# A change to a kernel

A Trainium2 kernel in raw Bass. Each change is traced through the code before it is run; then its result is given, and at the end why.

## The inputs

The reference program's inputs, by name, type and shape:

~~~text
x: float32 [8, 256, 512]
ctx_2048: float32 [8, 256, 512]
mask_BxSxS2_ff0: float32 [8, 256, 256]
g_xattn: float32 [1]
g_ffn: float32 [1]
L0_xattn_wq: float32 [512, 512]
L0_xattn_bq: float32 [512]
L0_xattn_wk: float32 [512, 512]
L0_xattn_bk: float32 [512]
L0_xattn_wv: float32 [512, 512]
L0_xattn_bv: float32 [512]
L0_xattn_wo: float32 [512, 512]
L0_xattn_bo: float32 [512]
L0_ffn_w_gate: float32 [1408, 512]
L0_ffn_w_up: float32 [1408, 512]
L0_ffn_w_down: float32 [512, 1408]
L0_ffn_up_reorder_index: int32 [512]
L0_ffn_down_reorder_index: int32 [1408]
~~~

## The kernel

This version passes the check below. Parts that the changes do not touch are left out, as marked.

~~~python
from contextlib import ExitStack
import concourse.bass as bass
from concourse import mybir
F32 = mybir.dt.float32
BF16 = mybir.dt.bfloat16
FP16 = mybir.dt.float16
ALU = mybir.AluOpType
ACT = mybir.ActivationFunctionType
AX = mybir.AxisListType
P = 128
ROUND = 1.5 * 2.0**23
TWO20 = 2.0**20
M_LEAST = 2.0**14 * (1 + 2.0**-5)
# ... lines 14 to 17 left out
def need(eng, sem, count):
    if isinstance(count, int) and count <= 0:
        return
    eng.wait_ge(sem, count)
def need_alone(eng, passed, *waits):
    counts = [n if isinstance(n, int) else eng.to_reg(n) for _, n in waits]
    eng.wait_ge(*passed)
    for (sem, _), n in zip(waits, counts):
        need(eng, sem, n)
def build(nc, x, ctx_in, mask, g_xattn, g_ffn, wq, bq, wk, bk, wv, bv, wo, bo,
          w_gate, w_up, w_down, up_index, down_index, out):
    NB, N, C = x.shape
    L = ctx_in.shape[1]
    I = w_gate.shape[0]
    H = 16
    Dh = C // H
    NT = N // P
    CC = C // P
    IC = I // P
    LC = L // P
    HG = H // 4
    ISD = float(Dh) ** -0.5
    assert (NT, CC, LC, Dh, HG, SLOTS) == (2, 4, 2, 32, 4, H) and N == L == 256 and IC * P == I
    CHUNKS = [(0, 512), (512, 512), (1024, I - 1024)]
    NCH = len(CHUNKS)
    W_UNITS = 2 * IC + CC
    JOBS_W = 2 * IC + CC * NCH
    JOBS = NT + NT * NCH
    REP = 16 * 16
    assert JOBS_W % 2 == 0 and JOBS % 2 == 0
    with ExitStack() as stack:
# ... lines 49 to 52 left out
        wqT = sb("wqT", [P, CC, C], BF16)
        woT = sb("woT", [P, CC, C], BF16)
        wkT = sb("wkT", [P, CC, C])
        wvT = sb("wvT", [P, CC, C])
# ... lines 57 to 59 left out
        wo_scale = sb("wo_scale", [P, C])
        bo_row = sb("bo_row", [P, C])
        bv_row = sb("bv_row", [P, C])
# ... lines 63 to 76 left out
        index = sb("index", [P, IC], mybir.dt.int32)
        ident = sb("ident", [P, P])
        ident_h = sb("ident_h", [P, P], BF16)
# ... lines 80 to 83 left out
        c_in = sb("c_in", [P, NT, C])
        mask_sb = sb("mask_sb", [P, 2, NT, L])
        x_plus = sb("x_plus", [P, 2, NT, C])
        xq = sb("xq", [P, NT, C], BF16)
        turned = sb("turned", [P, IC * P], BF16)
# ... lines 89 to 94 left out
        v_sb = sb("v_sb", [P, 2, LC, C])
# ... lines 96 to 105 left out
        oT = sb("oT", [P, HG, N])
        rows = sb("rows", [P, NT, C])
        os_ = sb("os", [P, 3, NT])
        x2 = sb("x2", [P, NT, C])
# ... lines 110 to 113 left out
        x2s = sb("x2s", [P, 5, NT])
        x2T = sb("x2T", [P, CC, N], BF16)
        gate = sb("gate", [P, 2, 512])
        up = sb("up", [P, 2, 512])
        th = sb("th", [P, 512])
        t_sb = sb("t_sb", [P, NT, I])
        ts_ = sb("ts", [P, 4, NT])
# ... lines 121 to 127 stand in the diff
        y2 = qf[:, :, :].rearrange("p a b -> p (a b)")
        diag_w = th[:, 0:2 * P].rearrange("p (a b) -> p a b", a=2)
        up_h = up[:, :, :].rearrange("p a b -> p (a b)").bitcast(BF16)
        bank = [stack.enter_context(nc.psum_tensor(f"bank_{n}", [P, 512], F32))
                for n in ("s0", "s1", "t0", "t1", "o", "a", "g", "u")]
# ... lines 133 to 153 stand in the diff
            if w < 2 * IC:
# ... lines 155 to 161 stand in the diff
            width, j0 = unit_of(w)[3:]
            return [(j0 + k, off, n) for k, (off, n) in enumerate([(0, C)] if width == C else CHUNKS)]
# ... lines 164 to 167 left out
        def _(sp):
# ... lines 169 to 175 left out
            sp.wait_ge(s["wq_loaded"], 16)
            def step(b, par, A):
                if not A:
# ... lines 179 to 185 stand in the diff
                if isinstance(b, int) and b == 0:
                    sp.wait_ge(s["w8_ints"], 2)
                    sp.wait_ge(s["pro_turned"], 8)
# ... lines 189 to 203 left out
        def _(pool):
# ... lines 205 to 214 left out
            pool.wait_ge(s["pow_const"], 1)
# ... lines 216 to 229 stand in the diff
                B2 = b - 2
                for slot in range(SLOTS):
                    if A and slot == 0:
                        need_alone(pool, (s["pow_const"], 1), (s["x_moments"], b + 1))
# ... lines 234 to 244 stand in the diff
                        pool.tensor_tensor(rstd2[:, :], ve2[:, :], neg_half[:, :], ALU.pow).then_inc(s["x2_var"], 1)
                    if A and slot == 4:
                        if isinstance(b, int) and b == 0:
# ... lines 248 to 253 left out
                    if D and 6 <= slot < 6 + NT * NCH:
# ... lines 255 to 260 left out
                        pool.tensor_tensor(up[:, c % 2, 0:w], gate[:, c % 2, 0:w], up[:, c % 2, 0:w], ALU.mult).then_inc(s["gu_ready"], 1)
                    if D and slot in (13, 15):
                        t = (slot - 13) // 2
# ... lines 264 to 281 stand in the diff
                    pool.wait_ge(s["stored"], 16 * (b - 1))
                    pool.sem_inc(s["x2_free"], 1)
# ... lines 284 to 291 left out
        def _(act):
# ... lines 293 to 318 left out
            def step(b, par, A, NEW, OLD, D, W):
                B2 = b - 2
                def at_most(v, cap):
                    return min(v, cap) if isinstance(v, int) else v
                def mag_t(t, chunks):
                    act.wait_ge(s["t_scaled"], 8 * B2 + 4 * t + 4)
                    for k in chunks:
# ... lines 326 to 329 left out
                        act.activation(t_sb[:, t, off:off + w], t_sb[:, t, off:off + w], ACT.Copy,
                                       scale=ts_[:, 2, t:t + 1]).then_inc(s["mag_ready"], 1)
                def mag_x2(t):
                    act.wait_ge(s["x2_scaled"], 5 * B2 + 5)
                    act.wait_ge(s["q8_ready"], JOBS_W + JOBS * B2 + t - 1)
# ... lines 335 to 355 stand in the diff
                        need(act, s["q_stacked"], REP * b)
                        for o in range(2):
                            ins = act.activation(hi[:, 2 * hf + o, :], k_bank(W, hf)[:, o * L:(o + 1) * L], ACT.Identity,
                                                 bias=bk_col[:, 2 * hf + o:2 * hf + o + 1])
# ... lines 360 to 364 left out
                    if D and slot in (12, 14):
# ... lines 366 to 369 left out
                        else:
                            act.wait_ge(s["d_ps"], 1 + 2 * B2 + 1)
                        act.activation(turned[:, 8 * P:IC * P], half(U_BANK)[:, 0:(IC - 8) * P], ACT.Copy).then_inc(s["tT_out_act"], 1)
                    if D and slot in (10, 12):
# ... lines 374 to 391 stand in the diff
                        h = slot - LEAD if slot >= LEAD else slot + 4
                        hb = par if slot >= LEAD else 1 - par
# ... lines 394 to 408 left out
                    if OLD and slot % 4 == 1:
                        g = slot // 4
# ... lines 411 to 416 stand in the diff
                            act.wait_ge(s["tT_ps"], 1 + 2 * B2)
# ... lines 418 to 420 left out
                    if A and slot == 3:
                        act.wait_ge(s["x_scaled"], 5 * b + 5)
                        for t in range(NT):
# ... lines 424 to 431 stand in the diff
                        act.wait_ge(s["k_stacked"], REP * (b + 1))
# ... lines 433 to 470 left out
        def _(pe):
# ... lines 472 to 505 left out
            def step(b, par, A, NEW, OLD, D, W):
                B2 = b - 2
                def score(slot):
# ... lines 509 to 511 left out
                    need(pe, s["masked"], n - 1)
                    for t in range(NT):
# ... lines 514 to 519 stand in the diff
                    if NEW and slot == LEAD:
# ... lines 521 to 525 left out
                    if NEW if slot > LEAD else OLD:
                        pe.wait_ge(s["exped"], n)
                        need(pe, s["turned_out"], n - 2)
                        for lc in range(LC):
                            for t in range(NT):
# ... lines 531 to 536 stand in the diff
                        if g == 0:
                            pe.wait_ge(s["v_ready"], 2 * b)
# ... lines 539 to 541 left out
                        for lc in range(LC):
                            for j in range(4):
                                ins = pe.matmul(O_BANK[32 * j:32 * j + 32, 0:N],
# ... lines 545 to 573 stand in the diff
                        need(pe, s["sx_ready"], b)
# ... lines 575 to 589 left out
                    if A and slot in (2, 3):
# ... lines 591 to 595 left out
                        else:
                            pe.wait_ge(s["y_scaled"], 2 * (b - 1))
# ... lines 598 to 623 stand in the diff
                            for t in range(NT):
# ... lines 625 to 658 stand in the diff
                        if c6 == 0:
                            pe.wait_ge(s["x2T_ready"], b - 1)
                            if A:
                                pe.wait_ge(s["k_lo"], 2 * b + 2)
                        for bk_, wT, free, done in ((G_BANK, wgT, "g_ready", "g_ps"), (U_BANK, wuT, "u_ready", "u_ps")):
                            pe.wait_ge(s[free], 1 + 6 * B2 + c6)
                            for c in range(CC):
# ... lines 666 to 671 stand in the diff
                        if t == 0:
                            pe.wait_ge(s["g_ready"], 1 + 6 * (b - 1))
# ... lines 674 to 710 left out
        def _(dve):
# ... lines 712 to 746 left out
            for n, raw in enumerate((kk[:, 1], qq[:, 0])):
                dve.wait_ge(s["w8_rounded"], n + 1)
                dve.tensor_scalar((rows if n == 0 else x2)[:, :, :].rearrange("p t c -> p (t c)").bitcast(BF16),
# ... lines 750 to 760 stand in the diff
                    return min(v, cap) if isinstance(v, int) else v
                def q_scale(hf):
# ... lines 763 to 776 left out
                def q_low(hf):
                    dve.wait_ge(s["q_hi"], 2 * b + hf + 1)
                    for o in range(2):
                        c = 2 * hf + o
                        ins = dve.scalar_tensor_tensor(lo[:, c, :], qf[:, o, :], bq_col[:, c:c + 1], hi[:, c, :], ALU.add,
                                                       ALU.subtract)
                    ins.then_inc(s["q_lo"], 1)
                def v_out(lt):
# ... lines 785 to 810 stand in the diff
                    if NEW if slot >= LEAD else OLD:
                        hb = par if slot >= LEAD else 1 - par
                        masks = [(s["mask_loaded"], 16 * (b + 1))] if slot == LEAD else []
                        need_alone(dve, (s["consts"], 3), (s["scored"], n + 1), (s["turned_ps"], n - 1), *masks)
                        for t in range(NT):
                            ins = dve.tensor_tensor_reduce(prob[:, hp, t, :], S_BANK[hp][:, t * L:(t + 1) * L], mask_sb[:, hb, t, :],
                                                           -1.0, 3.4e38, ALU.add, ALU.min, neg_max[:, hp, t:t + 1])
                        ins.then_inc(s["masked"], 1)
# ... lines 819 to 841 stand in the diff
                        dve.tensor_scalar(turned[:, 0:2 * N], A_BANK[:, :], ROUND, None, ALU.subtract).then_inc(s["xT_out_dve"], 1)
                    if A and slot == 7:
# ... lines 844 to 853 left out
                    if OLD and slot in (14, 15):
                        t = slot - 14
                        if t == 0:
                            dve.wait_ge(s["exped"], 16 * b)
                            dve.reciprocal(rinv[:, :], row_sum[:, 1 - par, :]).then_inc(s["sums_inv"], 1)
# ... lines 859 to 865 stand in the diff
                    if OLD and slot == 15:
                        dve.wait_ge(s["o_scaled"], 4 * b - 2)
                        dve.tensor_scalar(os_[:, 1, :], os_[:, 0, :], 1.0 / 127.0, EPS_Q, ALU.mult, ALU.max).then_inc(s["o_scaled"], 1)
                        dve.wait_ge(s["o_scaled"], 4 * b - 1)
                        dve.reciprocal(os_[:, 2, :], os_[:, 1, :]).then_inc(s["o_scaled"], 1)
                    if D and 6 <= slot < 6 + NT * NCH:
                        c = slot - 6
                        t, (off, w) = c // NCH, CHUNKS[c % NCH]
                        dve.wait_ge(s["g_ps"], 6 * B2 + c + 1)
                        dve.wait_ge(s["t_ready"], 1 + 6 * B2 + max(c - 1, 0))
# ... lines 876 to 890 stand in the diff
                            dve.wait_ge(s["wf_scaled"], k0 + 1)
                            dve.tensor_scalar(wf_s[:, p2:p2 + 1], wf_max[:, p2:p2 + 1], 1.0 / 448.0, None, ALU.mult).then_inc(s["wf_scaled"], 1)
# ... lines 893 to 906 left out
                    if A and slot == 0:
# ... lines 908 to 914 left out
# ... lines 915 to 920 stand in the diff
# ... lines 921 to 927 left out
# ... lines 928 to 934 stand in the diff
                        ins.then_inc(s["x2_stats"], 1)
                        need_alone(dve, (s["consts"], 3), (s["x2_stats"], b - 1))
# ... lines 937 to 942 stand in the diff
                        ins.then_inc(s["x2_centred"], 1)
                        dve.wait_ge(s["x2_centred"], b - 1)
                        dve.tensor_reduce(x2s[:, 0, :], rows[:, :, :], AX.X, ALU.max, apply_absolute_value=True).then_inc(s["x2_scaled"], 1)
                        dve.wait_ge(s["x2_scaled"], 5 * B2 + 1)
                        dve.tensor_scalar(x2s[:, 1, :], x2s[:, 0, :], 1.0 / 448.0, None, ALU.mult).then_inc(s["x2_scaled"], 1)
# ... lines 948 to 950 left out
                        dve.tensor_scalar(x2s[:, 3, :], x2s[:, 2, :], TWO20, None, ALU.mult).then_inc(s["x2_scaled"], 1)
                        dve.wait_ge(s["x2_var"], 2 * (b - 1))
                        dve.tensor_tensor(x2s[:, 4, :], x2s[:, 1, :], rstd2[:, :], ALU.mult).then_inc(s["x2_scaled"], 1)
# ... lines 954 to 961 left out
                    if A and slot == 4:
                        need(dve, s["sx_ps"], b)
                        for t in range(NT):
# ... lines 965 to 974 stand in the diff
                        t_to_fp8(1, (0, 1) if slot == 12 else (2,))
                    if D and slot == 5 + NT * NCH:
# ... lines 977 to 984 stand in the diff
                        k0 = 8 * B2 + 4 * t
                        dve.tensor_reduce(ts_[:, 0, t:t + 1], t_sb[:, t, :], AX.X, ALU.max, apply_absolute_value=True).then_inc(s["t_scaled"], 1)
                        dve.wait_ge(s["t_scaled"], k0 + 1)
                        dve.tensor_scalar(ts_[:, 1, t:t + 1], ts_[:, 0, t:t + 1], 1.0 / 448.0, None, ALU.mult).then_inc(s["t_scaled"], 1)
                        dve.wait_ge(s["t_scaled"], k0 + 2)
# ... lines 990 to 995 stand in the diff
                        if t == 0:
                            dve.wait_ge(s["q_hi"], at_most(2 * (b + 1), 2 * NB))
# ... lines 998 to 1030 left out
~~~

## The check

Each version is built for the chip and then run in the instruction-level simulator with its race detector on. The run must end, and the outputs must be finite and agree with the reference within bounds. A version can fail by a data race, a semaphore race, a deadlock, NaN or inf, wrong values, a read of memory that it has not written, or a refusal by the build. The simulator fills memory that was never written with NaN and refuses most reads of bytes that still belong to an earlier tile.

## Change 1, to the kernel above

~~~diff
--- before.py
+++ after.py
@@ -121,7 +121,6 @@
         mag = sb("mag", [P, 2, 512])
         q8 = sb("q8", [P, NT * I], BF16)
         centred = q8[:, 0:2 * NT * C].bitcast(F32).rearrange("p (t c) -> p t c", t=NT)
-        ctxT = t_sb[:, 1, 0:CC * L].rearrange("p (c l) -> p c l", c=CC)
         neg_mean = xs[:, 5, :]
         xT = turned[:, 0:CC * N].rearrange("p (c n) -> p c n", c=CC)
         tT = turned[:, :].rearrange("p (c n) -> p c n", c=IC)
@@ -133,21 +132,22 @@
         S_BANK, T_BANK, O_BANK, A_BANK, G_BANK, U_BANK = bank[0:2], bank[2:4], bank[4], bank[5], bank[6], bank[7]
         def half(bk_):
             return bk_[:, :].bitcast(BF16)
-        names = """x_loaded ctx_loaded mask_loaded small_loaded row_loaded wq_loaded wk_loaded wv_loaded wo_loaded wf_loaded_0 wf_loaded_1 index_loaded
+        names = """x_loaded ctx_loaded mask_loaded small_loaded row_loaded wq_loaded wk_loaded wv_loaded wo_loaded wf_loaded_0 wf_loaded_1
+        wf_loaded_2 wf_loaded_3 index_loaded
         consts_zero consts pow_const bias_ready tanh_ready w8_scaled w8_rounded w8_ints pro_turned pro_out_act pro_out_dve
         wo_diag wo_bc wo_scale_ready wf_scaled wf_diag wf_turned wf_out_dve wf_out_act
         x_stats x_moments x_neg_mean x_var x_centred x_plus_ready x_scaled x_rounded xT_ps xT_out_dve xT_out_act x_diag sx_ps
         sx_ready ctxT_ps ctxT_ready k_ps k_hi k_lo q_ps q_scaled q_hi q_lo k_stacked q_stacked v_ps v_ready
         scored masked exped turned_ps turned_out pv_done oT_ready sums_inv
         o_ps o_normed o_scaled o_rounded oqT_ps oq_out_dve oq_out_act y_ps y_scaled x2_ready x2_stats x2_moments x2_var
-        x2_centred x2_scaled mag_ready mag_floored sum_ready q8_ready x2T_ps x2T_ready g_ps u_ps g_ready u_ready tanh_done
+        x2_centred x2_scaled mag_ready mag_floored pool_sum_ready sum_ready q8_ready x2T_ps x2T_ready g_ps u_ps g_ready u_ready tanh_done
         u_scaled gu_ready t_ready t_scaled tT_ps tT_out_dve tT_out_act d_ps y2_ready out_ready x2_free stored""".split()
         s = {n: sem(n) for n in names}
         block = stack.enter_context(nc.Block())
+        def ctxT(c):
+            return c_in[:, c % 2, (c // 2) * L:(c // 2 + 1) * L]
         def k_bank(W, hf):
             return A_BANK if W or hf == 0 else G_BANK
-        def v_bank(W, lt):
-            return A_BANK if W or lt == 1 else U_BANK
         def unit_of(w):
             if w < IC:
                 return wgT, wg_scale, w, C, w
@@ -155,7 +155,7 @@
                 return wuT, wu_scale, w - IC, C, w
             return wdT, wd_scale, w - 2 * IC, I, 2 * IC + NCH * (w - 2 * IC)
         def unit_raw(w):
-            return gate[:, w % 2, :] if w < 2 * IC else t_sb[:, 0, :]
+            return (gate, x2)[w % 4 // 2][:, w % 2, :] if w < 2 * IC else t_sb[:, w % 2, :]
         def unit_q(w):
             return up_h[:, (w % 2) * 1024:(w % 2) * 1024 + C] if w < 2 * IC else up_h[:, 0:I]
         def unit_jobs(w):
@@ -179,7 +179,7 @@
                     return
                 need_alone(sp, (s["wq_loaded"], 16), (s["x_plus_ready"], b), (s["x_centred"], b))
                 sp.dma_start(x_in[:, :, :], x[bass.ds(b, 1)].rearrange("o (t p) c -> p (o t) c", p=P)).then_inc(s["x_loaded"], 16)
-                need_alone(sp, (s["wq_loaded"], 16), (s["ctxT_ps"], 2 * b))
+                need_alone(sp, (s["wq_loaded"], 16), (s["v_ps"], 2 * b))
                 sp.dma_start(c_in[:, :, :], ctx_in[bass.ds(b, 1)].rearrange("o (t p) c -> p (o t) c", p=P)).then_inc(s["ctx_loaded"], 16)
                 need_alone(sp, (s["wq_loaded"], 16), (s["masked"], 16 * (b - 1)))
                 sp.dma_start(mask_sb[:, par, :, :], mask[bass.ds(b, 1)].rearrange("o (t p) l -> p (o t) l", p=P)).then_inc(s["mask_loaded"], 16)
@@ -216,14 +216,17 @@
             pool.wait_ge(s["index_loaded"], 16)
             def load_unit(w):
                 if w < 2 * IC:
-                    need(pool, s["q8_ready"], w - 1)
+                    need(pool, s["q8_ready"], w - 3)
+                    if w in (2, 3):
+                        pool.wait_ge(s["pro_turned"], 12)
                     src = w_gate if w < IC else w_up
                     c = w % IC
-                    pool.indirect_dma_start(unit_raw(w), None, src, bass.IndirectOffsetOnAxis(ap=index[:, c:c + 1], axis=0)).then_inc(s[f"wf_loaded_{w % 2}"], 16)
+                    pool.indirect_dma_start(unit_raw(w), None, src, bass.IndirectOffsetOnAxis(ap=index[:, c:c + 1], axis=0)).then_inc(s[f"wf_loaded_{w % 4}"], 16)
                 else:
-                    need(pool, s["q8_ready"], unit_of(w)[4] if w > 2 * IC else w - 1)
+                    if w >= 2 * IC + 2:
+                        pool.wait_ge(s["q8_ready"], unit_of(w - 1)[4])
                     r = w - 2 * IC
-                    pool.dma_start(unit_raw(w), w_down[r * P:(r + 1) * P, :]).then_inc(s[f"wf_loaded_{w % 2}"], 16)
+                    pool.dma_start(unit_raw(w), w_down[r * P:(r + 1) * P, :]).then_inc(s[f"wf_loaded_{w % 4}"], 16)
             load_unit(0)
             load_unit(1)
             def step(b, par, A, OLD, D, W):
@@ -234,11 +237,11 @@
                         pool.tensor_scalar(ve[:, :], mv[:, :, 1], EPS_LN, None, ALU.add).then_inc(s["x_var"], 1)
                         pool.wait_ge(s["x_var"], 2 * b + 1)
                         pool.tensor_tensor(rstd[:, :], ve[:, :], neg_half[:, :], ALU.pow).then_inc(s["x_var"], 1)
-                    if D and slot == 2:
+                    if D and slot == 1:
                         for t in range(NT):
                             pool.wait_ge(s["y_scaled"], 2 * B2 + t + 1)
                             pool.tensor_tensor(x2[:, t, :], x2[:, t, :], x_plus[:, par, t, :], ALU.add).then_inc(s["x2_ready"], 1)
-                    if D and slot == 3:
+                    if D and slot == 2:
                         need_alone(pool, (s["pow_const"], 1), (s["x2_moments"], b - 1))
                         pool.tensor_scalar(ve2[:, :], mv2[:, :, 1], EPS_LN, None, ALU.add).then_inc(s["x2_var"], 1)
                         pool.wait_ge(s["x2_var"], 2 * B2 + 1)
@@ -264,18 +267,21 @@
                         pool.wait_ge(s["y2_ready"], 1 + 2 * B2 + t + 1)
                         pool.tensor_tensor(x2[:, t, :], x2[:, t, :], y2, ALU.add).then_inc(s["out_ready"], 1)
                     for u in W and wf_steps(b, slot) or []:
-                        if 1 <= u <= 2 * IC:
+                        if u + 2 < 2 * IC + 2:
+                            load_unit(u + 2)
+                        elif u + 1 < W_UNITS:
+                            load_unit(u + 1)
+                        if 2 <= u <= 2 * IC and u % 2 == 0:
                             v = u - 1
                             need(pool, s["wf_turned"], v - 1)
                             pool.wait_ge(s["mag_ready"], v + 1)
                             m, raw = mag[:, v % 2, :], unit_raw(v)
                             pool.tensor_scalar(m, m, M_LEAST, None, ALU.max).then_inc(s["mag_floored"], 1)
-                            pool.wait_ge(s["mag_floored"], v + 1)
-                            pool.tensor_tensor(raw, m, raw, ALU.add).then_inc(s["sum_ready"], 1)
-                            pool.wait_ge(s["sum_ready"], v + 1)
+                            pool.wait_ge(s["mag_floored"], v // 2 + 1)
+                            pool.tensor_tensor(raw, m, raw, ALU.add).then_inc(s["pool_sum_ready"], 1)
+                            pool.wait_ge(s["pool_sum_ready"], v // 2 + 1)
+                            pool.wait_ge(s["q8_ready"], v)
                             pool.tensor_tensor(unit_q(v), m, raw, ALU.subtract).then_inc(s["q8_ready"], 1)
-                        if 2 <= u + 1 < W_UNITS:
-                            load_unit(u + 1)
                 if D:
                     pool.wait_ge(s["out_ready"], 1 + 2 * (b - 1))
                     pool.dma_start(out[bass.ds(b - 2, 1)].rearrange("o (t p) c -> p (o t) c", p=P), x2[:, :, :]).then_inc(s["stored"], 16)
@@ -335,21 +341,13 @@
                     act.activation(mag[:, t, :], rows[:, t, :], ACT.Abs, scale=x2s[:, 3, t:t + 1])
                     act.activation(rows[:, t, :], rows[:, t, :], ACT.Copy, scale=x2s[:, 2, t:t + 1]).then_inc(s["mag_ready"], 1)
                 for slot in range(SLOTS):
-                    if D and slot == 1:
-                        act.wait_ge(s["oqT_ps"], b - 1)
-                        act.wait_ge(s["d_ps"], 1 + 2 * B2)
-                        act.activation(turned[:, 2 * N:4 * N], U_BANK[:, :], ACT.Identity, bias=-ROUND).then_inc(s["oq_out_act"], 1)
                     if A and slot in (1, 2):
                         hf = slot - 1
                         act.wait_ge(s["ctxT_ps"], 2 * b + hf + 1)
-                        if hf == 0:
-                            need(act, s["v_ps"], 2 * b)
-                            if not (isinstance(b, int) and b < 2):
-                                act.wait_ge(s["q8_ready"], JOBS_W + JOBS * B2)
-                        act.activation(ctxT[:, 2 * hf:2 * hf + 2, :], A_BANK[:, :].rearrange("p (c l) -> p c l", c=2),
+                        act.activation(c_in[:, :, hf * L:(hf + 1) * L], A_BANK[:, :].rearrange("p (c l) -> p c l", c=2),
                                        ACT.Copy).then_inc(s["ctxT_ready"], 1)
                     if D and slot == 4:
-                        mag_x2(0)
+                        mag_x2(1)
                     if A and slot in (3, 4):
                         hf = slot - 3
                         act.wait_ge(s["k_ps"], 2 * b + hf + 1)
@@ -374,18 +372,6 @@
                         mag_t((slot - 10) // 2, (0, 1))
                     if D and slot in (11, 13):
                         mag_t((slot - 11) // 2, (2,))
-                    if D and slot == 0:
-                        act.wait_ge(s["o_scaled"], 4 * (b - 1))
-                        for t in range(NT):
-                            ins = act.activation(rows[:, t, :], rows[:, t, :], ACT.Identity, bias=ROUND,
-                                                 scale=os_[:, 2, t:t + 1])
-                        ins.then_inc(s["o_rounded"], 1)
-                    if D and 6 <= slot < 6 + NT * NCH:
-                        c = slot - 6
-                        t, w = c // NCH, CHUNKS[c % NCH][1]
-                        act.wait_ge(s["u_ps"], 1 + 6 * B2 + c + 1)
-                        act.wait_ge(s["t_ready"], 1 + 6 * B2 + max(c - 1, 0))
-                        act.activation(up[:, c % 2, 0:w], U_BANK[:, 0:w], ACT.Copy, scale=x2s[:, 4, t:t + 1]).then_inc(s["u_ready"], 1)
                     n = 16 * b + slot - LEAD
                     head_par = slot % 2
                     if NEW if slot >= LEAD else OLD:
@@ -411,6 +397,22 @@
                         act.wait_ge(s["pv_done"], 4 * (b - 1) + g + 1)
                         need(act, s["o_ps"], 2 * (b - 1))
                         act.activation(oT[:, g, :], O_BANK[:, 0:N], ACT.Copy).then_inc(s["oT_ready"], 1)
+                    if OLD and slot == 15:
+                        act.wait_ge(s["o_scaled"], 4 * b)
+                        for t in range(NT):
+                            ins = act.activation(rows[:, t, :], rows[:, t, :], ACT.Identity, bias=ROUND,
+                                                 scale=os_[:, 2, t:t + 1])
+                        ins.then_inc(s["o_rounded"], 1)
+                    if D and 6 <= slot < 6 + NT * NCH:
+                        c = slot - 6
+                        t, w = c // NCH, CHUNKS[c % NCH][1]
+                        act.wait_ge(s["u_ps"], 1 + 6 * B2 + c + 1)
+                        act.wait_ge(s["t_ready"], 1 + 6 * B2 + max(c - 1, 0))
+                        act.activation(up[:, c % 2, 0:w], U_BANK[:, 0:w], ACT.Copy, scale=x2s[:, 4, t:t + 1]).then_inc(s["u_ready"], 1)
+                    if D and slot == 0:
+                        act.wait_ge(s["oqT_ps"], b - 1)
+                        act.wait_ge(s["d_ps"], 1 + 2 * B2)
+                        act.activation(turned[:, 2 * N:4 * N], U_BANK[:, :], ACT.Identity, bias=-ROUND).then_inc(s["oq_out_act"], 1)
                     if A and slot == 1:
                         act.wait_ge(s["x_neg_mean"], b + 1)
                         if not (isinstance(b, int) and b < 2):
@@ -424,8 +426,8 @@
                             ins = act.activation(centred[:, t, :], centred[:, t, :], ACT.Identity,
                                                  bias=ROUND, scale=xs[:, 4, t:t + 1])
                         ins.then_inc(s["x_rounded"], 1)
-                    if D and slot == 4:
-                        mag_x2(1)
+                    if D and slot == 3:
+                        mag_x2(0)
                     if A and slot in (8, 9):
                         hf = slot - 8
                         act.wait_ge(s["q_scaled"], 2 * b + hf + 1)
@@ -514,6 +516,16 @@
                         ins = pe.matmul(S_BANK[slot % 2][:, t * L:(t + 1) * L], qq[:, hb, h, t * P:(t + 1) * P], kk[:, hb, h, :],
                                         start=(t == 0), stop=True, skip_group_check=True)
                     ins.then_inc(s["scored"], 1)
+                def project_q(hf):
+                    if hf == 0:
+                        pe.wait_ge(s["xT_out_act"], b + 1)
+                    else:
+                        pe.wait_ge(s["q_scaled"], 2 * b + 1)
+                    for o in range(2):
+                        for c in range(CC):
+                            ins = pe.matmul(A_BANK[:, o * N:(o + 1) * N], wqT[:, c, (2 * hf + o) * P:(2 * hf + o + 1) * P],
+                                            xT[:, c, :], start=(c == 0), stop=(c == CC - 1), skip_group_check=True)
+                    ins.then_inc(s["q_ps"], 1)
                 for slot in range(SLOTS):
                     n = 16 * b + slot - LEAD
                     hp = slot % 2
@@ -531,6 +543,23 @@
                                 ins = pe.transpose(T_BANK[1 - hp][:, lc * N + t * P:lc * N + (t + 1) * P],
                                                    prob[:, 1 - hp, t, lc * P:(lc + 1) * P], ident[:, :])
                         ins.then_inc(s["turned_ps"], 1)
+                    if D and slot == 0:
+                        pe.wait_ge(s["o_rounded"], b - 1)
+                        pe.wait_ge(s["y2_ready"], 1 + 2 * B2)
+                        pe.wait_ge(s["tT_out_act"], 1 + 2 * B2)
+                        for c in range(CC):
+                            for t in range(NT):
+                                ins = pe.transpose((G_BANK, U_BANK)[c // 2][:, (c % 2) * N + t * P:(c % 2) * N + (t + 1) * P],
+                                                   rows[:, t, c * P:(c + 1) * P], ident[:, :])
+                        ins.then_inc(s["oqT_ps"], 1)
+                    if D and slot == 1:
+                        pe.wait_ge(s["oq_out_dve"], b - 1)
+                        pe.wait_ge(s["oq_out_act"], b - 1)
+                        for t, bk_ in enumerate((U_BANK, G_BANK)):
+                            for c in range(CC):
+                                ins = pe.matmul(bk_[:, :], xT[:, c, t * P:(t + 1) * P], woT[:, c, :], start=(c == 0),
+                                                stop=(c == CC - 1))
+                            ins.then_inc(s["y_ps"], 1)
                     if OLD and slot % 4 == 1:
                         g = slot // 4
                         pe.wait_ge(s["turned_out"], 16 * (b - 1) + 4 * g + 4)
@@ -545,29 +574,20 @@
                                                 v_sb[:, 1 - par, lc, (4 * g + j) * Dh:(4 * g + j + 1) * Dh],
                                                 probT[:, j, lc, :], start=(lc == 0), stop=(lc == LC - 1), skip_group_check=True)
                         ins.then_inc(s["pv_done"], 1)
-                    if OLD and slot in (14, 15):
-                        t = slot - 14
-                        if t == 0:
-                            pe.wait_ge(s["oT_ready"], 4 * b)
-                            if A:
-                                pe.wait_ge(s["v_ready"], 2 * b + 2)
-                            else:
-                                pe.wait_ge(s["o_normed"], 2 * (b - 1))
+                    if OLD and slot == 14:
+                        pe.wait_ge(s["oT_ready"], 4 * b)
+                        if A:
+                            pe.wait_ge(s["v_ready"], 2 * b + 2)
                         else:
-                            pe.wait_ge(s["o_normed"], 2 * (b - 1) + 1)
-                        for g in range(HG):
-                            ins = pe.transpose(A_BANK[:, g * P:(g + 1) * P], oT[:, g, t * P:(t + 1) * P], ident[:, :])
-                        ins.then_inc(s["o_ps"], 1)
-                    if D and slot == 5:
-                        pe.wait_ge(s["q8_ready"], JOBS_W + JOBS * B2 + NT)
-                        pe.wait_ge(s["y_scaled"], 2 * (b - 1))
-                        if A:
-                            pe.wait_ge(s["v_ready"], 2 * b + 1)
-                        for c in range(CC):
-                            for t in range(NT):
-                                ins = pe.transpose(half(U_BANK)[:, c * N + t * P:c * N + (t + 1) * P],
-                                                   xq[:, t, c * P:(c + 1) * P], ident_h[:, :])
-                        ins.then_inc(s["x2T_ps"], 1)
+                            pe.wait_ge(s["o_normed"], 2 * (b - 1))
+                        for t, bk_ in enumerate((A_BANK, U_BANK)):
+                            if t == 1 and D:
+                                pe.wait_ge(s["tT_out_act"], 1 + 2 * (b - 1))
+                            elif t == 1:
+                                pe.wait_ge(s["wf_out_act"], W_UNITS)
+                            for g in range(HG):
+                                ins = pe.transpose(bk_[:, g * P:(g + 1) * P], oT[:, g, t * P:(t + 1) * P], ident[:, :])
+                            ins.then_inc(s["o_ps"], 1)
                     if A and slot == 6:
                         pe.wait_ge(s["x_diag"], b + 1)
                         need(pe, s["oT_ready"], 4 * (b - 1) + 2)
@@ -598,26 +618,23 @@
                         for o in range(2):
                             for c in range(CC):
                                 ins = pe.matmul(k_bank(W, hf)[:, o * L:(o + 1) * L], wkT[:, c, (2 * hf + o) * P:(2 * hf + o + 1) * P],
-                                                ctxT[:, c, :], start=(c == 0), stop=(c == CC - 1), skip_group_check=True)
+                                                ctxT(c), start=(c == 0), stop=(c == CC - 1), skip_group_check=True)
                         ins.then_inc(s["k_ps"], 1)
-                    if A and slot in (4, 9):
-                        lt = slot // 9
-                        if lt == 0 and W:
-                            pe.wait_ge(s["k_lo"], 2 * b + 2)
-                        elif lt == 0:
-                            pe.wait_ge(s["y_scaled"], 2 * (b - 1))
+                    if A and slot in (10, 11):
+                        lt = slot - 10
+                        if lt == 0:
+                            pe.wait_ge(s["q_scaled"], 2 * b + 2)
                         else:
-                            pe.wait_ge(s["q_scaled"], 2 * b + 2)
+                            pe.wait_ge(s["v_ready"], 2 * b + 1)
                         for c in range(CC):
-                            ins = pe.matmul(v_bank(W, lt)[:, :], ctxT[:, c, lt * P:(lt + 1) * P], wvT[:, c, :], start=(c == 0),
+                            ins = pe.matmul(A_BANK[:, :], ctxT(c)[:, lt * P:(lt + 1) * P], wvT[:, c, :], start=(c == 0),
                                             stop=(c == CC - 1))
                         ins.then_inc(s["v_ps"], 1)
                     if A and slot in (5, 6):
                         hf = slot - 5
                         if hf == 0:
                             pe.wait_ge(s["x_rounded"], b + 1)
-                            pe.wait_ge(s["k_lo"], 2 * b + 1)
-                            pe.wait_ge(s["v_ready"], 2 * b + 1)
+                            pe.wait_ge(s["k_lo"], 2 * b + (2 if W else 1))
                         else:
                             pe.wait_ge(s["xT_out_dve"], b + 1)
                         for c in range(2):
@@ -625,34 +642,16 @@
                                 ins = pe.transpose(A_BANK[:, c * N + t * P:c * N + (t + 1) * P],
                                                    centred[:, t, (2 * hf + c) * P:(2 * hf + c + 1) * P], ident[:, :])
                         ins.then_inc(s["xT_ps"], 1)
-                    if A and slot in (7, 8):
-                        hf = slot - 7
-                        if hf == 0:
-                            pe.wait_ge(s["xT_out_act"], b + 1)
-                        else:
-                            pe.wait_ge(s["q_scaled"], 2 * b + 1)
-                        for o in range(2):
-                            for c in range(CC):
-                                ins = pe.matmul(A_BANK[:, o * N:(o + 1) * N], wqT[:, c, (2 * hf + o) * P:(2 * hf + o + 1) * P],
-                                                xT[:, c, :], start=(c == 0), stop=(c == CC - 1), skip_group_check=True)
-                        ins.then_inc(s["q_ps"], 1)
-                    if D and slot == 0:
-                        pe.wait_ge(s["o_rounded"], b - 1)
-                        pe.wait_ge(s["y2_ready"], 1 + 2 * B2)
-                        pe.wait_ge(s["tT_out_act"], 1 + 2 * B2)
+                    if A and slot == 7:
+                        project_q(0)
+                    if D and slot == 5:
+                        pe.wait_ge(s["q8_ready"], JOBS_W + JOBS * B2 + NT)
+                        pe.wait_ge(s["y_scaled"], 2 * (b - 1))
                         for c in range(CC):
                             for t in range(NT):
-                                ins = pe.transpose((G_BANK, U_BANK)[c // 2][:, (c % 2) * N + t * P:(c % 2) * N + (t + 1) * P],
-                                                   rows[:, t, c * P:(c + 1) * P], ident[:, :])
-                        ins.then_inc(s["oqT_ps"], 1)
-                    if D and slot == 1:
-                        pe.wait_ge(s["oq_out_dve"], b - 1)
-                        pe.wait_ge(s["oq_out_act"], b - 1)
-                        for t, bk_ in enumerate((U_BANK, G_BANK)):
-                            for c in range(CC):
-                                ins = pe.matmul(bk_[:, :], xT[:, c, t * P:(t + 1) * P], woT[:, c, :], start=(c == 0),
-                                                stop=(c == CC - 1))
-                            ins.then_inc(s["y_ps"], 1)
+                                ins = pe.transpose(half(U_BANK)[:, c * N + t * P:c * N + (t + 1) * P],
+                                                   xq[:, t, c * P:(c + 1) * P], ident_h[:, :])
+                        ins.then_inc(s["x2T_ps"], 1)
                     if D and 5 <= slot < 5 + NT * NCH:
                         c6 = slot - 5
                         t, (off, w) = c6 // NCH, CHUNKS[c6 % NCH]
@@ -666,6 +665,8 @@
                                 ins = pe.matmul(bk_[:, 0:w], x2T[:, c, t * P:(t + 1) * P], wT[:, c, off:off + w], start=(c == 0),
                                                 stop=(c == CC - 1))
                             ins.then_inc(s[done], 1)
+                    if A and slot == 8:
+                        project_q(1)
                     if D and slot in (11, 13):
                         t = (slot - 11) // 2
                         pe.wait_ge(s["q8_ready"], JOBS_W + JOBS * B2 + NT + NCH * (t + 1))
@@ -750,11 +751,17 @@
                                   raw.rearrange("p h n -> p (h n)").bitcast(F32), ROUND, None, ALU.subtract).then_inc(s["w8_ints"], 1)
             for e in range(8, 12):
                 pro_evac(e)
-            def to_fp8(J_done, mag_, v, dst, w):
-                dve.wait_ge(s["mag_ready"], J_done)
-                dve.scalar_tensor_tensor(v, mag_[:, 0:w], M_LEAST, v, ALU.max, ALU.add).then_inc(s["sum_ready"], 1)
-                dve.wait_ge(s["sum_ready"], J_done)
-                dve.scalar_tensor_tensor(dst, mag_[:, 0:w], M_LEAST, v, ALU.max, ALU.subtract).then_inc(s["q8_ready"], 1)
+            def to_fp8(*jobs):
+                for J, m, v, dst, w in jobs:
+                    dve.wait_ge(s["mag_ready"], J + 1)
+                    dve.scalar_tensor_tensor(v, m[:, 0:w], M_LEAST, v, ALU.max, ALU.add).then_inc(s["sum_ready"], 1)
+                for J, m, v, dst, w in jobs:
+                    if isinstance(J, int) and J < 2 * IC:
+                        dve.wait_ge(s["sum_ready"], J // 2 + 1)
+                    else:
+                        dve.wait_ge(s["sum_ready"], J + 1 - IC)
+                    need(dve, s["q8_ready"], J)
+                    dve.scalar_tensor_tensor(dst, m[:, 0:w], M_LEAST, v, ALU.max, ALU.subtract).then_inc(s["q8_ready"], 1)
             def step(b, par, A, NEW, OLD, D, W):
                 B2 = b - 2
                 def at_most(v, cap):
@@ -785,26 +792,22 @@
                     dve.wait_ge(s["v_ps"], 2 * b + lt + 1)
                     if lt == 0:
                         need(dve, s["pv_done"], 4 * (b - 1))
-                    dve.tensor_tensor(v_sb[:, par, lt, :], v_bank(W, lt)[:, :], bv_row[:, :], ALU.add).then_inc(s["v_ready"], 1)
+                    dve.tensor_tensor(v_sb[:, par, lt, :], A_BANK[:, :], bv_row[:, :], ALU.add).then_inc(s["v_ready"], 1)
                 def t_chunk(c):
                     t, (off, w) = c // NCH, CHUNKS[c % NCH]
                     dve.wait_ge(s["tanh_done"], 6 * B2 + c + 1)
                     dve.wait_ge(s["gu_ready"], 6 * B2 + c + 1)
                     if c == 0:
                         dve.wait_ge(s["q8_ready"], JOBS_W + JOBS * B2)
-                    if c == NCH:
-                        dve.wait_ge(s["v_ps"], at_most(2 * (b + 1), 2 * NB))
                     dve.scalar_tensor_tensor(t_sb[:, t, off:off + w], th[:, 0:w], 1.0, up[:, c % 2, 0:w], ALU.add,
                                              ALU.mult).then_inc(s["t_ready"], 1)
                 def t_to_fp8(t, chunks):
                     if t == 0 and 0 in chunks:
                         dve.wait_ge(s["xT_ps"], at_most(2 * (b + 1), 2 * NB))
                         dve.wait_ge(s["tT_ps"], 1 + 2 * B2)
-                    for k in chunks:
-                        off, w = CHUNKS[k]
-                        J = NT + NCH * t + k
-                        to_fp8(JOBS_W + JOBS * B2 + J + 1, mag[:, J % 2, :], t_sb[:, t, off:off + w],
-                               q8[:, t * I + off:t * I + off + w], w)
+                    to_fp8(*[(JOBS_W + JOBS * B2 + NT + NCH * t + k, mag[:, (NT + NCH * t + k) % 2, :],
+                              t_sb[:, t, off:off + w], q8[:, t * I + off:t * I + off + w], w)
+                             for k, (off, w) in enumerate(CHUNKS) if k in chunks])
                 for slot in range(SLOTS):
                     n = 16 * b + slot - LEAD
                     hp = slot % 2
@@ -819,23 +822,12 @@
                     if A and slot == 9:
                         q_low(0)
                         q_scale(1)
-                    if D and slot == 1:
-                        dve.wait_ge(s["oqT_ps"], b - 1)
-                        dve.wait_ge(s["d_ps"], 1 + 2 * B2)
-                        dve.tensor_scalar(turned[:, 0:2 * N], G_BANK[:, :], ROUND, None, ALU.subtract).then_inc(s["oq_out_dve"], 1)
-                    if D and slot == 2:
-                        for t, bk_ in enumerate((U_BANK, G_BANK)):
-                            dve.wait_ge(s["y_ps"], 2 * B2 + t + 1)
-                            if t == 0:
-                                dve.wait_ge(s["x2_free"], 1 + B2)
-                            dve.scalar_tensor_tensor(x2[:, t, :], bk_[:, :], os_[:, 1, t:t + 1], wo_scale[:, :], ALU.mult,
-                                                     ALU.mult).then_inc(s["y_scaled"], 1)
                     if D and slot == 5:
                         dve.wait_ge(s["x2T_ps"], b - 1)
                         dve.wait_ge(s["u_ps"], 1 + 6 * B2)
                         dve.tensor_copy(x2T[:, :, :].rearrange("p c n -> p (c n)"), half(U_BANK)).then_inc(s["x2T_ready"], 1)
-                    if A and slot == 10:
-                        v_out(1)
+                    if A and slot in (11, 12):
+                        v_out(slot - 11)
                     if A and slot == 6:
                         dve.wait_ge(s["xT_ps"], 2 * b + 1)
                         need(dve, s["y_ps"], 2 * (b - 1))
@@ -859,7 +851,7 @@
                             dve.wait_ge(s["sums_inv"], b)
                         dve.wait_ge(s["o_ps"], 2 * (b - 1) + t + 1)
                         dve.tensor_tensor(rows[:, t, :].rearrange("p (h d) -> p h d", h=H),
-                                          A_BANK[:, :].rearrange("p (h d) -> p h d", h=H),
+                                          (A_BANK, U_BANK)[t][:, :].rearrange("p (h d) -> p h d", h=H),
                                           rinv[:, t * H:(t + 1) * H].unsqueeze(2).to_broadcast([P, H, Dh]), ALU.mult).then_inc(s["o_normed"], 1)
                         dve.wait_ge(s["o_normed"], 2 * (b - 1) + t + 1)
                         dve.tensor_reduce(os_[:, 0, t:t + 1], rows[:, t, :], AX.X, ALU.max, apply_absolute_value=True).then_inc(s["o_scaled"], 1)
@@ -876,15 +868,14 @@
                         dve.scalar_tensor_tensor(gate[:, c % 2, 0:w], G_BANK[:, 0:w], x2s[:, 4, t:t + 1], wg_scale[:, off:off + w],
                                                  ALU.mult, ALU.mult).then_inc(s["g_ready"], 1)
                     for u in W and wf_steps(b, slot) or []:
-                        if 2 * IC < u <= W_UNITS:
+                        if 1 <= u <= W_UNITS and (u - 1 >= 2 * IC or u % 2 == 1):
                             v = u - 1
-                            dve.wait_ge(s["wf_turned"], v)
-                            dve.wait_ge(s["q8_ready"], 2 * IC)
+                            need(dve, s["wf_turned"], v if v >= 2 * IC else v - 1)
                             for J, off, w in unit_jobs(v):
-                                to_fp8(J + 1, mag[:, J % 2, :], unit_raw(v)[:, off:off + w], unit_q(v)[:, off:off + w], w)
+                                to_fp8((J, mag[:, J % 2, :], unit_raw(v)[:, off:off + w], unit_q(v)[:, off:off + w], w))
                         if u < W_UNITS:
                             p2, k0 = u % 2, 4 * u
-                            dve.wait_ge(s[f"wf_loaded_{p2}"], 16 * (u // 2 + 1))
+                            dve.wait_ge(s[f"wf_loaded_{u % 4}"], 16 * (u // 4 + 1))
                             need(dve, s["wf_turned"], u - 1)
                             dve.tensor_reduce(wf_max[:, p2:p2 + 1], unit_raw(u)[:, 0:unit_of(u)[3]], AX.X, ALU.max,
                                               apply_absolute_value=True).then_inc(s["wf_scaled"], 1)
@@ -915,6 +906,17 @@
                         ins.then_inc(s["x_moments"], 1)
                         dve.wait_ge(s["x_moments"], b + 1)
                         dve.tensor_scalar(neg_mean[:, :], mv[:, :, 0], -1.0, None, ALU.mult).then_inc(s["x_neg_mean"], 1)
+                    if D and slot == 0:
+                        dve.wait_ge(s["oqT_ps"], b - 1)
+                        dve.wait_ge(s["d_ps"], 1 + 2 * B2)
+                        dve.tensor_scalar(turned[:, 0:2 * N], G_BANK[:, :], ROUND, None, ALU.subtract).then_inc(s["oq_out_dve"], 1)
+                    if D and slot == 1:
+                        for t, bk_ in enumerate((U_BANK, G_BANK)):
+                            dve.wait_ge(s["y_ps"], 2 * B2 + t + 1)
+                            if t == 0:
+                                dve.wait_ge(s["x2_free"], 1 + B2)
+                            dve.scalar_tensor_tensor(x2[:, t, :], bk_[:, :], os_[:, 1, t:t + 1], wo_scale[:, :], ALU.mult,
+                                                     ALU.mult).then_inc(s["y_scaled"], 1)
                     if A and slot == 2:
                         dve.wait_ge(s["x_centred"], b + 1)
                         dve.wait_ge(s["x_var"], 2 * b + 2)
@@ -928,7 +930,7 @@
                         dve.tensor_scalar(xs[:, 1, :], xs[:, 2, :], ISD, None, ALU.mult).then_inc(s["x_scaled"], 1)
                         dve.wait_ge(s["x_scaled"], 5 * b + 4)
                         dve.tensor_tensor(xs[:, 4, :], xs[:, 3, :], rstd[:, :], ALU.mult).then_inc(s["x_scaled"], 1)
-                    if D and slot == 3:
+                    if D and slot == 2:
                         dve.wait_ge(s["x2_ready"], 2 * (b - 1))
                         for t in range(NT):
                             ins = dve.bn_stats(stats2[:, t, :], x2[:, t, :])
@@ -937,6 +939,7 @@
                         for t in range(NT):
                             ins = dve.bn_aggr(mv2[:, t, :], stats2[:, t, :])
                         ins.then_inc(s["x2_moments"], 1)
+                    if D and slot == 3:
                         dve.wait_ge(s["x2_moments"], b - 1)
                         for t in range(NT):
                             ins = dve.tensor_scalar(rows[:, t, :], x2[:, t, :], mv2[:, t, 0:1], None, ALU.subtract)
@@ -965,10 +968,7 @@
                             ins = dve.tensor_scalar(diag[:, t, :], ident[:, :], xs[:, 1, t:t + 1], None, ALU.mult)
                         ins.then_inc(s["x_diag"], 1)
                     if D and slot == 4:
-                        for t in range(NT):
-                            to_fp8(JOBS_W + JOBS * B2 + t + 1, mag[:, t, :], rows[:, t, :], xq[:, t, :], C)
-                    if A and slot == 4:
-                        v_out(0)
+                        to_fp8(*[(JOBS_W + JOBS * B2 + t, mag[:, t, :], rows[:, t, :], xq[:, t, :], C) for t in range(NT)])
                     if D and slot in (10, 11):
                         t_to_fp8(0, (0, 1) if slot == 10 else (2,))
                     if D and slot in (12, 13):
@@ -977,8 +977,6 @@
                         t_chunk(NT * NCH - 1)
                     if A and slot == 8:
                         q_scale(0)
-                    if A and slot == 9:
-                        q_low(1)
                     if D and slot in (9, 11):
                         t = (slot - 9) // 2
                         dve.wait_ge(s["t_ready"], 1 + 6 * B2 + NCH * (t + 1))
@@ -990,6 +988,8 @@
                         dve.reciprocal(ts_[:, 2, t:t + 1], ts_[:, 1, t:t + 1]).then_inc(s["t_scaled"], 1)
                         dve.wait_ge(s["t_scaled"], k0 + 3)
                         dve.tensor_scalar(ts_[:, 3, t:t + 1], ts_[:, 2, t:t + 1], TWO20, None, ALU.mult).then_inc(s["t_scaled"], 1)
+                    if A and slot == 9:
+                        q_low(1)
                     if D and slot in (13, 15):
                         t = (slot - 13) // 2
                         dve.wait_ge(s["d_ps"], 1 + 2 * B2 + t + 1)
~~~

### Trace

**Step 1. The hunks in order.**
- The `ctxT` alias on `t_sb[:, 1]` goes. `ctxT(c)` becomes a slice of `c_in`, and `v_bank` goes, so V always uses A_BANK.
- Names: `wf_loaded_2`, `wf_loaded_3` and `pool_sum_ready` are added.
- `unit_raw`: gate/up units rotate over four rows (`gate` 0, 1, `x2` 0, 1). Down units rotate over `t_sb` rows 0, 1.
- SP: the reload of `c_in` waits on `v_ps` instead of `ctxT_ps`.
- Pool: `load_unit` gets new waits and four semaphores. The x2 work moves one slot earlier. The weight loop loads further ahead and rounds odd units only.
- ACT: `ctxT` is copied into `c_in`. `o_rounded` moves to slot 15 of the previous step. The `oq` copy moves to slot 0, and `mag_x2` to slots 3 and 4.
- PE: `project_q`, the `oqT` and `y` blocks move. Both O transposes run at slot 14 (A_BANK, U_BANK). V runs at slots 10 and 11.
- DVE: `to_fp8` takes several jobs. Even W units round on DVE. The `v_out`, `oq`, `y`, `x2` and `q_low(1)` blocks move.

**Step 2. `c_in` transposed in place.** Does ACT overwrite columns still to be transposed? For hf 0 ACT writes `c_in[:, :, 0:256]`, and for hf 1 columns 256 to 511. Chunks c = 0, 1 come from columns 0 to 255 of both token rows. The transpose lines themselves are left out, but `act.wait_ge(s["ctxT_ps"], 2 * b + hf + 1)` puts each half's write after its own transposes. The map agrees: chunk c = 2·hf + i lands at `c_in[:, i, hf*L:]`, and `ctxT(c)` reads `c % 2`, `c // 2`. The reload waits `v_ps` 2b, meaning both V groups of the previous batch. K matmuls precede these on PE, where matmuls complete in program order. This holds.

**Step 3. `o_rounded` and its counts.** At step b with OLD, DVE makes four `o_scaled` increments, so step 1 ends at 4. The new `act.wait_ge(s["o_scaled"], 4 * b)` asks for 4. PE at step b, slot 0, waits `o_rounded` b − 1; the first increment is at b = 1 and the first wait at b = 2 asks 1. The counts agree.

**Step 4. U_BANK at slot 14.** For D, `tT_out_act` stands at 1 + 2(b−2) + 2 = 1 + 2(b−1) after ACT's slot 14, which is the value PE awaits. DVE reads `(A_BANK, U_BANK)[t]` after `o_ps` 2(b−1)+t+1, and the next U write at slot 0 waits `o_rounded`, which follows that read. For b = 1 PE waits `wf_out_act` W_UNITS. Whether every unit is evacuated before that point depends on `wf_steps`, which is left out, so no verdict rests on it.

**Step 5. `to_fp8` counts.** DVE rounds even v: v = 0 asks `sum_ready` 1, v = 2 asks 2, v = 2IC−2 asks IC. The first down job J = 2IC asks J + 1 − IC = IC + 1, which is next. Pool rounds v = 1, 3, …, 2IC−1 and asks `mag_floored` v//2 + 1 = 1, 2, …, IC. `q8_ready` is chained: Pool waits v and DVE waits J, so the increments from two engines stay in order. A two-job call needs `mag_ready` for J and J+1. The x2 pair, on `mag_x2`, waits only `q8_ready` base + t − 1, at most what earlier jobs gave. No cycle appears there.

**Step 6. Raw rows of the gate/up units.** Unit w shares a row with w − 4. `need(pool, s["q8_ready"], w - 3)` means unit w − 4 is rounded. For w = 2, 3 the `x2` rows wait `pro_turned` 12. Unit u waits `wf_loaded_{u%4}` for 16·(u//4 + 1): u = 0 asks 16, u = 4 asks 32. This assumes exactly one load per unit.

**Step 7. Is each unit loaded exactly once?** `load_unit(0)` and `load_unit(1)` come before the steps. Inside, `if u + 2 < 2 * IC + 2: load_unit(u + 2)`, that is u < 2IC; otherwise `elif u + 1 < W_UNITS: load_unit(u + 1)`.
- u = 0 loads 2; u = 1 loads 3.
- u = 2IC−2 loads 2IC.
- u = 2IC−1: 2IC + 1 < 2IC + 2 holds, so it loads 2IC + 1.
- u = 2IC: 2IC + 2 < 2IC + 2 fails; 2IC + 1 < W_UNITS = 2IC + 4, so it loads 2IC + 1 again.
- u = 2IC+1 loads 2IC+2; u = 2IC+2 loads 2IC+3.

Unit 2IC+1 is loaded twice, provided `wf_steps` yields both values of u, as the other loads require.

**Step 8. Does anything order the two loads?** Both write all of `t_sb[:, 1, :]` (2IC+1 is odd) from the same rows of `w_down`, and both increment `wf_loaded_{(2IC+1) % 4}` by 16. In `load_unit`, `if w >= 2 * IC + 2` is false for 2IC+1, so no wait guards either issue. Between the two, Pool's loop at odd u = 2IC−1 has no rounding work, and at u = 2IC the load comes before the rounding. No printed Pool line waits on any `wf_loaded` semaphore. The Trainium skill's DMA page states that two DMAs through the same engine or queue are not ordered, and only the completion semaphore orders them. The two writes of one row are therefore unordered.

**Step 9. Readers of that row.** At u = 2IC+1 DVE waits 16·((2IC+1)//4 + 1), which covers one load for this unit, then runs `tensor_reduce` on `unit_raw(u)`. The second DMA may still be writing, and DVE's wait does not ask for its completion. `to_fp8` later writes `v`, the same bytes, in place; a late second DMA would put unscaled weights back. The count can also be reached by a mixture of both DMAs' increments, which the same page warns of for two DMAs sharing a semaphore. So a semaphore fault accompanies the data race. The second DMA's write comes before its increment, so the memory conflict is met first.

**Step 10. Remaining places.** `load_unit(2IC+2)` waits `unit_of(2IC+1)[4]`, the jobs through unit 2IC, so row 0 is free. Row 1 for 2IC+3 waits all jobs of 2IC+1. The `x2` move keeps `y_scaled` → `x2_ready` → `x2_stats` in order: Pool slot 1, DVE slot 2, Pool variance slot 2, DVE slot 3. V at slots 10 and 11 waits `q_scaled` 2b+2 and then `v_ready` 2b+1 before reusing A_BANK. These close.

**Step 11. Weighing.** The duplicated load of unit 2IC+1 follows from the two printed conditions and needs no particular schedule to be unordered. The forecast is a data race on `t_sb[:, 1, :]`, between the two down-weight DMAs or between the second one and the DVE reduce. The shared semaphore count ranks second, and a deadlock at `wf_out_act` is only an unseen possibility.

Verdict before the run: it fails with a data race (chance of passing: 7 in 100).

### Result

The version failed with a semaphore race.

~~~text
SemaphoreRace: Pool (I-479) increments semaphore 111:wf_loaded_2 from 80 to 96 and is not ordered after DVE (I-4736)'s wait for it >= 80, which can be met by Pool (I-447) (incremented it to 80) and also by this update: on hardware the wait may pass after either.
~~~

## Trying a fix

Semaphore `wf_loaded_2` serves units 2, 6, 10, 14, 18 and 22, so 80 is unit 18 (I-447), DVE's wait for 80 is its `u` = 18, and 80 to 96 is unit 22 (I-479). Gate and up loads wait `q8_ready` w - 3, and later down loads wait on earlier units; only the first two down loads are unguarded, so 22 must be 2·IC. The change's `if w >= 2 * IC + 2:` exempts it. Pool issues it at `u` = 20 knowing only `q8_ready` 18, through unit 17, which can be reached before DVE waits for unit 18. A repair must supply `q8_ready` 19: unit 18's rounding follows that wait. Unit 23 gets the same w - 3 rule. Step 7's duplicate load of 2·IC + 1, on `wf_loaded_3`, is mended in the `elif`.

~~~diff
--- before.py
+++ after.py
@@ -224,6 +224,5 @@
                     pool.indirect_dma_start(unit_raw(w), None, src, bass.IndirectOffsetOnAxis(ap=index[:, c:c + 1], axis=0)).then_inc(s[f"wf_loaded_{w % 4}"], 16)
                 else:
-                    if w >= 2 * IC + 2:
-                        pool.wait_ge(s["q8_ready"], unit_of(w - 1)[4])
+                    pool.wait_ge(s["q8_ready"], unit_of(w - 1)[4] if w >= 2 * IC + 2 else w - 3)
                     r = w - 2 * IC
                     pool.dma_start(unit_raw(w), w_down[r * P:(r + 1) * P, :]).then_inc(s[f"wf_loaded_{w % 4}"], 16)
@@ -270,5 +269,5 @@
                         if u + 2 < 2 * IC + 2:
                             load_unit(u + 2)
-                        elif u + 1 < W_UNITS:
+                        elif 2 * IC < u < W_UNITS - 1:
                             load_unit(u + 1)
                         if 2 <= u <= 2 * IC and u % 2 == 0:
~~~

Unit 22's load now follows unit 18's rounding, hence DVE's wait for 80. Unit 23 loads once, at `u` = 21; units 24 and 25 load at `u` = 23 and 24, so every `wf_loaded` count matches. The added wait needs DVE's work at `u` = 19 before Pool's load at `u` = 20, the pattern already used for unit 20, so a deadlock is unlikely. The main risk is a hidden second fault among the many moved blocks. Chance of passing: 77 in 100.

The patched version passed the check.

The try's "must supply `q8_ready` 19" is too strict: that count is enough, but any order after DVE's wait for 80, or a Pool wait for `wf_loaded_2` 80 before load 22, would also do. That Pool and DVE each take every `u` once and in rising order rests on `wf_steps`, which is left out.

The run bears out the `q8_ready` order for unit 22 and the single load of unit 23 together; neither edit was run alone, nor the patched version on a chip. The patch cures the fault. It gives up issuing load 22 before unit 18 is rounded. For unit 23, `w - 3` asks for 20, which Pool's own rounding of unit 19 already supplies, so there it adds no more than the end of that rounding. The check found no other fault.

## Why change 1 failed

An increment that a wait did not count, but that can help to meet it in place of one that it counted, must be ordered after that wait, or after the increments that it counted. Before the change the old branch's `else w - 1` guarded the first down load.

By the Trainium skill's DMA page, a semaphore shared by two DMAs in flight can reach its count through the later one's early increments, so a chip could read weights that have not landed (not run).

The trace in hindsight. Step 6 checked row reuse for the gate and up units, whose guard is `w - 3`, and the load counts, but not the order of an increment against the previous wait on its semaphore; step 10 resumed at `load_unit(2IC+2)`. Step 7 listed the load of unit 2IC, but no step asked what guards it. Step 8 quoted `if w >= 2 * IC + 2` as false for 2IC+1 and did not draw the same conclusion for 2IC. Since 2IC and 2IC−4 share `w % 4`, Pool's last `q8_ready` count would have shown that unit 2IC−4 need not have been rounded.

Step 9 had the right mechanism, increments of two DMAs mixing in one count, but applied it to the second load of unit 2IC+1. Its last sentence and step 11's forecast put a memory conflict first, though the unguarded load of 2IC is issued earlier and the run reported a semaphore race.

The double load in step 7 is real, but it counts in `wf_loaded_3`, which the message does not name. The patched version drops it.

To carry over. When DMA loads rotate over several semaphores and a new branch takes over the rotation, check for the branch's first units that the load is ordered after the consumer's wait on the previous load of the same semaphore, or after that previous load's full count, even if the destination buffer is different and free.
